# A change to a kernel

A Trainium2 kernel in raw Bass. Each change is traced through the code before it is run; then its result is given, and at the end why.

## The inputs

From the reference program:

~~~python
kernel_name = 'mk_adaln_ffn_d2_seqx_r2_8f540e'
~~~

The reference program's inputs, by name, type and shape:

~~~text
x: float32 [4, 1024, 1024]
fside_BxSxS_0: float32 [4, 1024, 1024]
cond_512: float32 [4, 256]
L0_cond_w: float32 [1024]
L0_cond_u: float32 [1024]
L0_ffn_weight: float32 [1024, 1024]
L0_ffn_scale_weight: float32 [1024]
L0_ffn_bias: float32 [1024]
L1_cond_w: float32 [1024]
L1_cond_u: float32 [1024]
L1_ffn_norm_w: float32 [1024]
L1_ffn_router_w: float32 [32, 1024]
L1_ffn_w1: float32 [32, 1024, 1024]
L1_ffn_w2: float32 [32, 512, 1024]
L1_ffn_sg: float32 [1024, 1024]
L1_ffn_su: float32 [1024, 1024]
L1_ffn_sd: float32 [1024, 1024]
~~~

## The kernel

This version passes the check below. Parts that the changes do not touch are left out, as marked.

~~~python
import concourse.bass as bass
from concourse import mybir
from contextlib import ExitStack
import numpy as np
BATCH, SEQ, CH, COND = 4, 1024, 1024, 256
EXPERTS, TOPK, INNER = 32, 4, 512
SHARED = 1024
P = 128
CB = CH // P
TOK = BATCH * SEQ
TT = TOK // P
BLOCKS = BATCH * CB
# ... lines 13 to 17 left out
UNITS_PER_HALF = BLOCKS // HALVES
# ... lines 19 to 23 left out
PUTS = 4
# ... lines 25 to 41 left out
def adaln_moe(nc, x_t, side_t, cond, w_all, u_all, lin_sb, norm_w, router_t, shared_w, expert_w, out):
# ... lines 43 to 46 left out
    ratio_dram = nc.dram_tensor("ratio_dram", (BLOCKS * P, SEQ), f32).ap()
    gated_dram = nc.dram_tensor("gated_dram", (BLOCKS * P, SEQ), f32).ap()
# ... lines 49 to 52 left out
    with ctx:
# ... lines 54 to 77 left out
        work = sb("work", part0 + 11 * HALF)
        K, X, EK, EKV, W, F, G, N = (work[:, i * SEQ:(i + 1) * SEQ] for i in range(8))
        side_of, x_of = (K, X), (X, K)
# ... lines 81 to 91 left out
        RESET, LG, CAND, INCL, SPARE = K, X, EK, F, G
        HOT = [b.bitcast(bf16)[:, i * SEQ:(i + 1) * SEQ] for b in (EKV, W) for i in range(2)]
# ... lines 94 to 105 left out
        decay = sb("decay", 2 * BLOCKS)
        uu = sb("uu", 2 * BLOCKS)
        open_part, past, edge, cap, low = (sb(name, 2 * BLOCKS) for name in ("open_part", "past", "edge", "cap", "low"))
# ... lines 109 to 115 left out
        before = sb("before", P, bf16)
# ... lines 117 to 119 left out
        neg_gain = sb("neg_gain", BLOCKS)
# ... lines 121 to 132 left out
        for name in (
            "k_in x_in ramp consts_in cond_in kc ek ekv euk h_fwd h_edge h_bwd h_all den g_ln g_inv nf n_edge nb "
# ... lines 135 to 138 left out
            "fill_set fill_out add_idx_set apart entry_ready listed_in slots_in cols_set w_hi w_lo w1_read w2_read "
# ... lines 140 to 154 left out
        def apart(eng):
            eng.sem_inc(s["apart"], 1)
        def wait(eng, name, value):
            if not (isinstance(value, int) and value <= 0):
                eng.wait_ge(s[name], value)
# ... lines 160 to 167 left out
        def final(h, which=HALVES - 1):
# ... lines 169 to 202 left out
        def with_halves(eng, unit, fill, tail, alone, weights=lambda: None):
            with eng.Fori(0, UNITS_PER_HALF - 1) as v:
                for par in range(2):
                    unit(2 * v + par, par, lambda i: alone(2 * v + par, i))
# ... lines 207 to 225 left out
        def _(sp):
# ... lines 227 to 236 left out
            def load_piece(h, k, step):
                for j in range(2):
                    wait(sp, "chunk" if j == 0 else "product", h * STEPS + (k - SLOTS + 1))
# ... lines 240 to 248 left out
            def load_cl(h, c):
                rows, cols = half_rows(h, c)
                if c < 2:
                    wait(sp, "c1", (h - 1) * CB + (CB - 2 + c + 1))
                else:
                    wait(sp, "c_lo", h * CB + (c - 1))
# ... lines 255 to 265 left out
            def load_xl(h, o):
                rows, cols = half_rows(h, o)
                wait(sp, "res", h * CB + (o - 1))
# ... lines 269 to 298 left out
            def unit(u, par, fill):
# ... lines 300 to 321 left out
                if isinstance(u, int) and u == 2 * UNITS_PER_HALF - 1:
                    return
                if i == 4:
                    load_raw(u + 1, 0)
                    load_raw(u + 1, 1)
                if i == 7:
                    load_raw(u + 1, 2)
                    load_raw(u + 1, 3)
            def weights():
                for m in range(4):
                    sp.wait_ge(split_sem[m], 8 * 16 + 1)
                for k, i in first_half[:AHEAD]:
                    load_piece(0, k, i)
            sp.wait_ge(s["prep"], 1)
            sp.dma_start(K, side_t[0:P, :]).then_inc(s["k_in"], 16)
            sp.wait_ge(s["gated"], 1)
            sp.dma_start(X, x_t[0:P, :]).then_inc(s["x_in"], 16)
            for m in range(4):
                load_raw(0, m)
            with_halves(sp, unit, fill, tail, alone, weights)
            def load_weights(j):
                for q in range(GROUPS):
                    sp.wait_ge(s["w_lo"], (j - 1) * PIECES + (2 * q + 3 if q < 4 else q + 6))
                    sp.dma_start(stage[:, q * GC:(q + 1) * GC],
                                 expert_w[ds((j * GROUPS + q) * P, P), :]).then_inc(w_in[q], 16)
            load_weights(1)
            with sp.Fori(2, EXPERTS) as j:
                load_weights(j)
        @block.gpsimd
        def _(pool):
            pool.memset(ident[:, :], 0.0).then_inc(s["masks"], 1)
            pool.memset(allb[:, :], 1.0).then_inc(s["masks"], 1)
            pool.memset(before[:, :], 1.0).then_inc(s["masks"], 1)
            pool.memset(ones[:, :], 1.0).then_inc(s["masks"], 1)
            pool.wait_ge(s["masks"], 4)
            pool.affine_select(out=ident[:, :], in_=ident[:, :], compare_op=ALU.not_equal, fill=1.0,
                               base=0, pattern=[[-1, P]], channel_multiplier=1).then_inc(s["masks"], 1)
            pool.affine_select(out=before[:, :], in_=before[:, :], compare_op=ALU.is_gt, fill=0.0,
                               base=0, pattern=[[1, P]], channel_multiplier=-1).then_inc(s["masks"], 1)
            pool.memset(neg_ident, 0.0).then_inc(s["masks"], 1)
            pool.wait_ge(s["masks"], 7)
            pool.affine_select(out=neg_ident, in_=neg_ident, compare_op=ALU.not_equal, fill=-1.0,
                               base=0, pattern=[[-1, P]], channel_multiplier=1).then_inc(s["masks"], 1)
            pool.iota(ramp[:, :], pattern=[[1, EXPERTS]], base=0, channel_multiplier=0).then_inc(s["ramp"], 1)
            pool.memset(no_slots, 0).then_inc(s["fill_set"], 1)
            pool.wait_ge(s["fill_set"], 1)
            pool.iota(no_slots.rearrange("p (c w) -> p c w", w=2)[:, :, 0], pattern=[[0, COLUMNS]],
                      base=TOK, channel_multiplier=1).then_inc(s["fill_set"], 1)
            pool.wait_ge(s["fill_set"], 2)
            pool.dma_start(slots_dram.rearrange("(p c) w -> p (c w)", p=P), no_slots).then_inc(s["fill_out"], 16)
            def gather_rows(g):
                at = pool.value_load(cols[0:1, ds(g, 1)], min_val=0, max_val=COLUMNS - 1)
                pool.tensor_copy(listed[:, ds(g * 2, 2)], slots[:, ds(at * 2, 2)]).then_inc(s["listed_in"], 1)
                pool.tensor_copy(row_idx[:, :], slots[:, ds(at * 2, 1)]).then_inc(s["row_idx_set"], 1)
                pool.wait_ge(s["listed_in"], g + 1)
                pool.wait_ge(s["row_idx_set"], g + 1)
                apart(pool)
                pool.indirect_dma_start(hx, None, rows_dram[:, :],
                                        bass.IndirectOffsetOnAxis(row_idx[:, :].bitcast(u32), 0)).then_inc(s["rows_in"], 16)
            def add_rows(g):
                pool.wait_ge(s["y_hi"], g + 2)
                pool.wait_ge(s["y_lo"], g + 2)
                pool.wait_ge(s["y_out"], 16 * (g + 1))
                pool.tensor_copy(add_idx[:, :], listed[:, ds(g * 2, 1)]).then_inc(s["add_idx_set"], 1)
                pool.wait_ge(s["add_idx_set"], g + 1)
                apart(pool)
                pool.indirect_dma_start(out[:, :], bass.IndirectOffsetOnAxis(add_idx[:, :].bitcast(u32), 0),
                                        y, None, compute_op=ALU.add).then_inc(s["y_out"], 16)
            def put_entries(t):
                par = t % PUTS
                if t >= PUTS:
                    pool.wait_ge(put_sem[par], t // PUTS * (16 * TOPK))
                for k in range(TOPK):
                    apart(pool)
                    pool.indirect_dma_start(slots_dram[:, :],
                                            bass.IndirectOffsetOnAxis(where[:, t * TOPK + k:t * TOPK + k + 1].bitcast(u32), 0),
                                            entry[:, 2 * (t * TOPK + k):2 * (t * TOPK + k) + 2], None).then_inc(put_sem[par], 16)
            def clip(u, par):
                pool.wait_ge(s["k_in"], (u + 1) * 16)
                wait(pool, "h_fwd", u * 2)
# ... lines 402 to 411 stand in the diff
            pool.iota(entry.rearrange("p (t k w) -> p t k w", k=TOPK, w=2)[:, :, :, 0],
                      pattern=[[P, TT], [0, TOPK]], base=0, channel_multiplier=1).then_inc(s["ramp"], 1)
            pool.iota(listed[:, 0:LIST_TILES], pattern=[[1, LIST_TILES]], base=0, channel_multiplier=0).then_inc(s["ramp"], 1)
            pool.wait_ge(s["ramp"], 3)
            pool.wait_ge(s["fill_out"], 16)
            pool.wait_ge(s["entry_ready"], 1)
            for t in range(EARLY):
                put_entries(t)
            pool.wait_ge(s["entry_ready"], 2)
            for t in range(EARLY, TT):
                put_entries(t)
            for q in range(PUTS):
                pool.wait_ge(put_sem[q], 16 * (TT // PUTS * TOPK))
            pool.wait_ge(s["res"], HALVES * CB)
            pool.dma_start(slots, slots_dram.rearrange("(p c) w -> p (c w)", p=P)).then_inc(s["slots_in"], 16)
            pool.wait_ge(s["zero_out"], 16)
            pool.wait_ge(s["z_out"], 16 * HALVES)
            pool.wait_ge(s["cols_set"], 1)
            pool.wait_ge(s["slots_in"], 16)
            gather_rows(0)
            pool.wait_ge(s["x_tr"], 1)
            gather_rows(1)
            tiles = pool.value_load(cuts[0:1, EXPERTS - 1:EXPERTS], min_val=EXPERTS - 1, max_val=ROUTED_TILES - 2) + 2
            pool.wait_ge(s["x_tr"], 2)
            gather_rows(2)
            pool.wait_ge(s["o_out"], 16 * HALVES * CB + 1)
            with pool.Fori(1, tiles) as g:
                pool.wait_ge(s["x_tr"], g + 2)
                gather_rows(g + 2)
                add_rows(g - 1)
            add_rows(tiles - 1)
            pool.wait_ge(s["rows_in"], (tiles + 2) * 16)
            pool.wait_ge(s["y_out"], (tiles + 1) * 16)
        @block.scalar
        def _(sc):
            sc.wait_ge(s["prep"], 1)
            sc.activation(tf[:, :], tf[:, :], ACT.Sigmoid).then_inc(s["prep_act"], 1)
            sc.wait_ge(s["cond_in"], 32)
            sc.activation(ww[:, :], ww[:, :], ACT.Exp).then_inc(s["prep_act"], 1)
            sc.wait_ge(s["prep_act"], 2)
            sc.activation(ww[:, :], ww[:, :], ACT.Exp, scale=-1.0).then_inc(s["prep_act"], 1)
            def sigmoid(place, src, steps, n, out_sem, bias=0.0):
                sc.activation(place, src, ACT.Exp, scale=-1.0, bias=bias).then_inc(s[steps], 1)
                sc.wait_ge(s[steps], n * 2 + 1)
                sc.activation(place, place, ACT.Ln, bias=ones[:, 0:1]).then_inc(s[steps], 1)
                sc.wait_ge(s[steps], n * 2 + 2)
                sc.activation(place, place, ACT.Exp, scale=-1.0).then_inc(s[out_sem], 1)
            def side_exp(u):
                sc.wait_ge(s["kc"], u + 1)
                sc.activation(EK, EK, ACT.Exp).then_inc(s["ek"], 1)
            def load_side(u, par):
                sc.wait_ge(s["gated"], u + 1)
                sc.dma_start(side_of[par], side_t[ds(u % BLOCKS * P, P), :]).then_inc(s["k_in"], 16)
            def load_x(u, par):
                sc.wait_ge(s["wv_done"], 2 * u)
                sc.dma_start(x_of[par], x_t[ds(u % BLOCKS * P, P), :]).then_inc(s["x_in"], 16)
            def unit(u, par, fill):
                fill(0)
                def edges(l):
                    at = ds(u + l * BLOCKS, 1)
                    sc.wait_ge(s["h_fwd"], u * 2 + l + 1)
                    apart(sc)
                    sc.activation(edge_in[:, 0:1], F[:, SEQ - 1:SEQ], ACT.Copy, scale=edge[:, at]).then_inc(s["h_edge"], 1)
                    sc.wait_ge(s["nf"], u * 2 + l + 1)
                    apart(sc)
                    sc.activation(edge_in[:, 1:2], G[:, SEQ - 1:SEQ], ACT.Copy, scale=edge[:, at]).then_inc(s["n_edge"], 1)
                def euk(l):
                    if l == 0:
                        sc.wait_ge(s["ratio"], u + 1)
                    else:
                        sc.wait_ge(s["gated_raw"], u + 1)
                    apart(sc)
                    sc.activation(W, side_of[par], ACT.Exp, bias=uu[:, ds(u + l * BLOCKS, 1)]).then_inc(s["euk"], 1)
                def inverse(l):
                    sc.wait_ge(s["den"], u * 2 + l + 1)
                    if l == 0:
                        sc.wait_ge(s["ratio_out"], u * 16 + 1)
                    else:
                        sc.wait_ge(s["gated_out"], (u + 1) * 16 + 1)
                    sc.activation(N, F, ACT.Ln).then_inc(s["g_ln"], 1)
                    if l == 1:
                        load_x(u + 1, 1 - par)
# ... lines 494 to 498 left out
                sigmoid(x_of[par], x_of[par], "sig_steps", u, "sig_x")
# ... lines 500 to 505 left out
                load_side(u + 1, 1 - par)
# ... lines 507 to 534 left out
            def silu(h, j):
                k = CB + 2 * j
                sc.wait_ge(s["product"], h * STEPS + (k + 1))
                wait(sc, "read_out", h * STEPS + k)
                sigmoid(SG, bank(k % 4), "silu_steps", h * CB + j, "silu_sig")
            def act_hi(h, j):
                sc.wait_ge(s["read_out"], scaled_gate(h, j) + 1)
                if j == 0:
                    wait(sc, "product", h * STEPS + CB)
# ... lines 544 to 552 left out
            def fill(h, i, first, prev, next_):
                if prev and i == 0:
                    act_hi(h - 1, CB - 1)
                if not before_all(h):
                    for o in range(CB):
                        if prev and i == step_d(o) + 3:
                            out_copy(h - 1, o)
                        if i == square_step(o):
                            sc.wait_ge(s["c1"], h * CB + (o + 1))
                            wait(sc, "sums", h * CB + o)
                            sc.activation(SQ, C1[o], ACT.Square).then_inc(s["sq"], 1)
                    for o in range(CB):
                        if i == step_l(o) + 1:
                            sc.wait_ge(s["read_out"], x_added(h, o, first))
                            wait(sc, "c1", h * CB + o)
# ... lines 568 to 632 left out
            sc.wait_ge(s["prep_act"], 4)
            sc.preload_act_table_set("natural_log_exp_and_others")
            sc.wait_ge(s["prep"], PREP + 3)
            sc.activation(past[:, :], open_part[:, :], ACT.Ln).then_inc(s["prep_act"], 1)
            sc.wait_ge(s["prep"], PREP + 8)
            side_exp(0)
            with_halves(sc, unit, fill, tail, alone)
            def split_weights(j, q, g):
                sc.wait_ge(s["w1_read"] if q < 4 else s["w2_read"],
                           (g - 1) * 4 + (q + 2) if q < 4 else (g - 1) * 2 + (q - 2))
                for part in parts(q):
                    split_part_hi(j, q, part)
            def silu(g, a):
                sc.wait_ge(s["w1_read"], g * 4 + 2 * a + 3)
                sc.wait_ge(s["a_tr"], g * 2 + 1)
                sc.activation(act[:, a * 256:a * 256 + 256], ps_h[:, a * 512:a * 512 + 256], ACT.Silu).then_inc(s["silu_done"], 1)
            def split_act(g, a):
                sc.wait_ge(s["a_tr"], g * 2 + a + 2)
                sc.activation(ahi[:, a * 256:a * 256 + 256], ps_at[a], ACT.Copy).then_inc(s["a_hi"], 1)
            def weigh(g):
                sc.wait_ge(s["w2_read"], g * 2 + 3)
                sc.wait_ge(s["y_out"], (g + 1) * 16)
                apart(sc)
                sc.activation(y[:, 0:512], ps_y[:, 0:512], ACT.Copy, scale=gain_of(g)).then_inc(s["y_hi"], 1)
            def opening(g):
                silu(g, 0)
                split_x(g + 1)
                silu(g, 1)
            def tile(g, j):
                if not (isinstance(g, int) and g < 2):
                    weigh(g - 2)
                split_act(g - 1, 0)
                split_act(g - 1, 1)
                silu(g, 0)
                split_x(g + 1)
                silu(g, 1)
            def head(g, j):
                for q in range(4):
                    split_weights(j, q, g)
                tile(g, j)
                split_weights(j, 4, g)
                split_weights(j, 5, g)
            def close(g):
                weigh(g - 1)
                split_act(g, 0)
                split_act(g, 1)
                weigh(g)
            expert_loop(sc, opening, head, tile, close)
        @block.vector
        def _(ve):
            ve.wait_ge(s["cond_in"], 32)
            ve.reduce_sum(tf[:, :], work[:, 0:BATCH * COND].rearrange("p (b d) -> p b d", b=BATCH),
                          axis=AX.X).then_inc(s["prep"], 1)
            ve.wait_ge(s["prep_act"], 3)
            ve.tensor_scalar(half_tf[:, :], tf[:, :], 0.5, 0.5, ALU.mult, ALU.add).then_inc(s["prep"], 1)
            for b in range(BATCH):
                ve.tensor_scalar(neg_gain[:, b * CB:(b + 1) * CB], tf[:, b:b + 1].to_broadcast([P, CB]), -0.2, -0.8,
                                 ALU.mult, ALU.add).then_inc(s["prep"], 1)
            ve.wait_ge(s["prep"], 2 + BATCH)
            for l in range(2):
                for b in range(BATCH):
                    ve.tensor_scalar(decay[:, l * BLOCKS + b * CB:l * BLOCKS + (b + 1) * CB], ww[:, l * CB:(l + 1) * CB],
                                     half_tf[:, b:b + 1], None, ALU.mult).then_inc(s["prep"], 1)
            ve.wait_ge(s["prep"], PREP)
            ve.wait_ge(s["consts_in"], 64)
            ve.tensor_scalar(open_part[:, :], decay[:, :], -1.0, 1.0, ALU.mult, ALU.add).then_inc(s["prep"], 1)
            ve.wait_ge(s["prep"], PREP + 1)
            ve.scalar_tensor_tensor(open_part[:, :], decay[:, :], 1.0, open_part[:, :], ALU.add, ALU.mult).then_inc(s["prep"], 1)
            ve.wait_ge(s["prep"], PREP + 2)
            ve.tensor_scalar(open_part[:, :], open_part[:, :], 1e-12, None, ALU.max).then_inc(s["prep"], 1)
            ve.wait_ge(s["prep"], PREP + 3)
            ve.reciprocal(low[:, :], open_part[:, :]).then_inc(s["prep"], 1)
            ve.wait_ge(s["prep"], PREP + 4)
            ve.tensor_tensor(edge[:, :], low[:, :], decay[:, :], ALU.mult).then_inc(s["prep"], 1)
            ve.tensor_scalar(cap[:, :], low[:, :], EXP30, None, ALU.mult).then_inc(s["prep"], 1)
            ve.wait_ge(s["prep"], PREP + 6)
            ve.tensor_scalar(low[:, :], low[:, :], 1e-8, None, ALU.mult).then_inc(s["prep"], 1)
            ve.wait_ge(s["prep_act"], 5)
            ve.tensor_tensor(uu[:, :], uu[:, :], past[:, :], ALU.subtract).then_inc(s["prep"], 1)
            ve.wait_ge(s["prep"], PREP + 8)
# ... lines 713 to 719 stand in the diff
                    at = ds(u + l * BLOCKS, 1)
                    d = decay[:, at].to_broadcast([P, SEQ])
                    ve.tensor_tensor_scan(F, d, EK, 0.0, ALU.mult, ALU.add).then_inc(s["h_fwd"], 1)
                    if l == 0:
                        ve.wait_ge(s["ekv"], u + 1)
                    ve.tensor_tensor_scan(G, d, EKV, 0.0, ALU.mult, ALU.add).then_inc(s["nf"], 1)
                    ve.wait_ge(s["h_fwd"], n + 1)
                    ve.wait_ge(s["h_edge"], n + 1)
                    ve.tensor_tensor_scan(F[:, ::-1], d, F[:, ::-1], edge_in[:, 0:1], ALU.mult, ALU.add).then_inc(s["h_bwd"], 1)
                    fill(4 * l + 1)
                    ve.wait_ge(s["euk"], n + 1)
                    ve.wait_ge(s["h_bwd"], n + 1)
                    ve.scalar_tensor_tensor(F, W, cap[:, at], F, ALU.min, ALU.add).then_inc(s["h_all"], 1)
                    ve.wait_ge(s["h_all"], n + 1)
                    ve.tensor_scalar(F, F, low[:, at], None, ALU.max).then_inc(s["den"], 1)
                    ve.scalar_tensor_tensor(W, W, cap[:, at], side_of[par], ALU.min, ALU.mult).then_inc(s["wv_done"], 1)
                    ve.wait_ge(s["nf"], n + 1)
                    ve.wait_ge(s["n_edge"], n + 1)
                    ve.tensor_tensor_scan(G[:, ::-1], d, G[:, ::-1], edge_in[:, 1:2], ALU.mult, ALU.add).then_inc(s["nb"], 1)
                    fill(4 * l + 2)
                    ve.wait_ge(s["nb"], n + 1)
                    ve.wait_ge(s["wv_done"], n + 1)
                    ve.tensor_tensor(G, G, W, ALU.add).then_inc(s["num"], 1)
                    fill(4 * l + 3)
                    ve.wait_ge(s["num"], n + 2)
                    ve.wait_ge(s["g_inv"], n + 1)
                    ve.wait_ge(s["den"], n + 1)
                    ve.tensor_tensor(W, F, N, ALU.mult).then_inc(s["newton1"], 1)
                    ve.wait_ge(s["newton1"], n + 1)
                    ve.scalar_tensor_tensor(W, W, 2.0, N, ALU.subtract, ALU.mult).then_inc(s["newton2"], 1)
                    ve.wait_ge(s["newton2"], n + 1)
                    ve.scalar_tensor_tensor(N, G, neg_gain[:, ds(u, 1)], W, ALU.mult, ALU.mult)\
                        .then_inc(s["gated_raw"] if l == 0 else s["ratio"], 1)
                    if l == 0:
                        ve.wait_ge(s["gated_raw"], u + 1)
                        ve.wait_ge(s["sig_x"], u + 1)
                        ve.tensor_tensor(N, N, x_of[par], ALU.mult).then_inc(s["gated"], 1)
                        fill(4)
            steps = [0]
            def done(instruction):
                steps[0] += 1
                instruction.then_inc(s["rt"], 1)
                ve.wait_ge(s["rt"], steps[0])
            te = lambda a: a.rearrange("p (t e) -> p t e", e=EXPERTS)
            per_e = lambda a, n: a.rearrange("p (o e) -> p o e", o=1).to_broadcast([P, n, EXPERTS])
            acc3 = acc[:, :].rearrange("p (t e) -> p t e", e=EXPERTS)
            tops3 = tops.rearrange("p (k t) -> p k t", k=TOPK)
            marks3 = marks.rearrange("p (k t) -> p k t", k=TOPK)
            entry4 = entry.bitcast(f32).rearrange("p (t k w) -> p t k w", k=TOPK, w=2)
            tiles_of = lambda t0, t1: slice(t0 * EXPERTS, t1 * EXPERTS)
            def rank(t0, t1, choices):
                n, at = t1 - t0, tiles_of(t0, t1)
                logits, cand = LG[:, at], CAND[:, at]
                by_t = lambda a: a.rearrange("p (t o) -> p t o", o=1).to_broadcast([P, n, EXPERTS])
                if choices[0] == 0:
                    done(ve.tensor_copy(te(logits), acc3[:, t0:t1, :]))
                for k in choices:
                    top, mark, hot = tops[:, k * TT + t0:k * TT + t1], marks[:, k * TT + t0:k * TT + t1], HOT[k][:, at]
                    done(ve.reduce_max(top, te(logits), axis=AX.X))
                    done(ve.tensor_tensor(te(cand), te(logits), by_t(top), ALU.is_equal))
                    done(ve.tensor_tensor(te(cand), te(cand), per_e(rev, n), ALU.mult))
                    done(ve.reduce_max(mark, te(cand), axis=AX.X))
                    done(ve.tensor_tensor(te(hot), te(cand), by_t(mark), ALU.is_equal))
                    done(ve.scalar_tensor_tensor(logits, hot, -1e30, logits, ALU.mult, ALU.add))
            def rank_start():
                ve.wait_ge(s["ratio_out"], 16 * BLOCKS + 1)
                ve.wait_ge(s["ramp"], 1)
                done(ve.tensor_copy(rampf, ramp[:, :]))
                done(ve.tensor_scalar(rev, rampf, -1.0, float(EXPERTS), ALU.mult, ALU.add))
                done(ve.tensor_scalar(ramp128, rampf, float(P), None, ALU.mult))
                done(ve.memset(RESET, 1.0))
                for t0, t1 in ((0, EARLY), (EARLY, TT)):
                    done(ve.memset(RESET[:, tiles_of(t0, t1)].rearrange("p (e t) -> p e t", t=t1 - t0)[:, :, 0:1], 0.0))
            def rank_end(t0, t1):
                n, at = t1 - t0, tiles_of(t0, t1)
                done(ve.tensor_copy(small[:, 0:n], tops[:, t0:t1]))
                ve.tensor_tensor(tops3[:, :, t0:t1], tops3[:, :, t0:t1],
                                 small[:, 0:n].rearrange("p (o t) -> p o t", o=1).to_broadcast([P, TOPK, n]),
                                 ALU.subtract).then_inc(s["rt_mask"], 1)
                done(ve.tensor_tensor(chosen[:, at], HOT[0][:, at], HOT[1][:, at], ALU.add))
# ... lines 800 to 932 left out
            def gated_up(h, j):
# ... lines 934 to 940 left out
                wait(ve, "a_lo_s", h * CB + j)
# ... lines 942 to 948 left out
            def split_z_lo(h, o):
                ve.wait_ge(s["z_hi"], h * CB + (o + 1))
                part = slice(o * HALF, (o + 1) * HALF)
                ve.tensor_tensor(zlo[:, part], Z[o % 2], zhi[:, part].bitcast(f32), ALU.subtract).then_inc(s["z_lo"], 1)
            def split_c_lo(h, c):
                ve.wait_ge(s["c_hi"], h * CB + (c + 1))
                part = slice(c * HALF, (c + 1) * HALF)
                ve.tensor_tensor(clo[:, part], RL[c % 2], chi[:, part].bitcast(f32), ALU.subtract).then_inc(s["c_lo"], 1)
            def down(h, o, k, hk):
                await_product(hk, k)
                if o == 0:
                    ve.wait_ge(s["a_lo_s"], (h + 1) * CB)
                ve.wait_ge(s["o_tr"], h * CB + (o + 1))
                ve.wait_ge(s["res"], h * CB + (o + 1))
                ve.tensor_tensor(OV, bank(k % 4), RES[:, o * HALF:(o + 1) * HALF], ALU.add).then_inc(s["read_out"], 1)
            def normalize(h):
                ve.wait_ge(s["sums"], h * CB + CB)
                ve.tensor_scalar(SQ, SUM_BANK, 1.0 / CH, 1e-6, ALU.mult, ALU.add).then_inc(s["mean"], 1)
                ve.wait_ge(s["r_exp"], h + 1)
                ve.wait_ge(s["mean"], h + 1)
                steps = h * 2
                ve.scalar_tensor_tensor(SG, R, -0.5, R, ALU.mult, ALU.mult).then_inc(s["newton_r"], 1)
                ve.wait_ge(s["newton_r"], steps + 1)
                ve.tensor_tensor(SG, SG, SQ, ALU.mult).then_inc(s["newton_r"], 1)
                ve.wait_ge(s["newton_r"], steps + 2)
                ve.scalar_tensor_tensor(R, SG, 1.5, R, ALU.add, ALU.mult).then_inc(s["r_set"], 1)
                ve.wait_ge(s["r_set"], h + 1)
                for o in range(CB):
                    if o < 2:
                        wait(ve, "l_tr", h)
                    else:
                        ve.wait_ge(s["z_lo"], h * CB + (o - 1))
                        ve.wait_ge(s["logits"], h * CB + (o - 1))
                    ve.scalar_tensor_tensor(Z[o % 2], C1[o], nrm[:, o:o + 1], R, ALU.mult, ALU.mult).then_inc(s["z"], 1)
                    if o:
                        split_z_lo(h, o - 1)
                split_z_lo(h, CB - 1)
            def fill(h, i, first, prev, next_):
                if prev and i == 0:
                    gated_up(h - 1, CB - 1)
                if prev and i == 1:
                    split_act_lo(h - 1, CB - 1)
                if not before_all(h):
                    for o in range(CB):
                        if i == step_l(o) + 2:
                            ve.wait_ge(s["sig1"], h * CB + (o + 1))
                            ve.wait_ge(rl_sem[o % 2], rl_arrived(h, o))
                            ve.tensor_tensor(C1[o], SG, RL[o % 2], ALU.mult).then_inc(s["c1"], 1)
                        if prev and i == step_d(o) + 1:
                            down(h - 1, o, number(step_d(o), False), h)
                        if i == step_l(o) + 1:
                            k = number(step_l(o), first)
                            await_product(h, k)
                            ve.wait_ge(xl_sem[o % 2], (h * (CB // 2) + (o // 2 + 1)) * 16)
                            ve.scalar_tensor_tensor(XL[o % 2], bank(k % 4), lsb[:, o:o + 1], XL[o % 2], ALU.mult, ALU.add)\
                                .then_inc(s["read_out"], 1)
                    for o in range(CB):
                        part = slice(o * HALF, (o + 1) * HALF)
                        if i == step_d(o) + 1:
                            if prev:
                                ve.wait_ge(s["read_out"], summed(h - 1, o))
                            ve.wait_ge(s["c1"], h * CB + (o + 1))
                            ve.scalar_tensor_tensor(RES[:, part], XL[o % 2], lsb[:, CB + o:CB + o + 1], C1[o],
                                                    ALU.add, ALU.add).then_inc(s["res"], 1)
                    if i == 2 * CB:
                        normalize(h)
                    if i == 2 * CB + 2:
                        ve.wait_ge(s["l_tr"], h + 1)
                        ve.tensor_copy(acc[:, ds(h * (HT * EXPERTS), HT * EXPERTS)].rearrange("p (t e) -> p t e", t=HT),
                                       Z_BANK.rearrange("p (t e) -> p t e", t=HT)[:, :, 0:EXPERTS]).then_inc(s["l_acc"], 1)
                    for j in range(CB - 1):
                        if i == step_g(j) + 2:
                            gated_up(h, j)
                        if i == step_g(j) + 3:
                            split_act_lo(h, j)
                if next_:
                    for c in range(CB):
                        if i == STEPS - CB + c:
                            split_c_lo(h + 1, c)
                if final(h, HALVES - 2) and i == 0:
# ... lines 1029 to 1034 stand in the diff
                    route_last(i)
            def tail():
                gated_up(HALVES - 1, CB - 1)
                split_act_lo(HALVES - 1, CB - 1)
                for o in range(CB):
                    split_part_lo(0, o // 2, o % 2)
                    if o == CB - 1:
                        split_x(0)
                    down(HALVES - 1, o, o - CB, HALVES)
                for q in range(4, GROUPS):
                    split_part_lo(0, q, 0)
            def split_part_lo(j, q, i):
                part = parts(q)[i]
                ve.wait_ge(s["w_hi"], j * PIECES + (2 * q + i + 1 if q < 4 else q + 5))
                ve.tensor_tensor(wlo[q][:, part], staged(q, part), whi[q][:, part].bitcast(f32), ALU.subtract).then_inc(s["w_lo"], 1)
            def split_x(g):
                ve.wait_ge(s["x_hi"], g + 1)
                ve.tensor_tensor(xlo, ps_xt[:, :], xhi.bitcast(f32), ALU.subtract).then_inc(s["x_lo"], 1)
            ve.wait_ge(s["masks"], 8)
            with_halves(ve, unit, fill, tail, lambda u, i: None)
            def split_weights(j, q):
                for i in range(len(parts(q))):
                    split_part_lo(j, q, i)
            def gate_up(g, a):
                ve.wait_ge(s["silu_done"], g * 2 + a + 1)
                part = act[:, a * 256:a * 256 + 256]
                ve.tensor_tensor(part, ps_h[:, a * 512 + 256:a * 512 + 512], part, ALU.mult).then_inc(s["act_done"], 1)
            def split_act(g, a):
                ve.wait_ge(s["a_hi"], g * 2 + a + 1)
                ve.tensor_tensor(alo[:, a * 256:a * 256 + 256], ps_at[a], ahi[:, a * 256:a * 256 + 256].bitcast(f32),
                                 ALU.subtract).then_inc(s["a_lo"], 1)
            def weigh(g):
                ve.wait_ge(s["w2_read"], g * 2 + 3)
                ve.wait_ge(s["y_out"], (g + 1) * 16)
                ve.tensor_scalar(y[:, 512:1024], ps_y[:, 512:1024], gain_of(g), None, ALU.mult).then_inc(s["y_lo"], 1)
            def opening(g):
                gate_up(g, 0)
                split_x(g + 1)
                gate_up(g, 1)
            def tile(g, j):
                if not (isinstance(g, int) and g < 2):
                    weigh(g - 2)
                split_act(g - 1, 0)
                split_act(g - 1, 1)
                gate_up(g, 0)
                split_x(g + 1)
                gate_up(g, 1)
            def head(g, j):
                for q in range(4):
                    split_weights(j, q)
                tile(g, j)
                split_weights(j, 4)
                split_weights(j, 5)
            def close(g):
                weigh(g - 1)
                split_act(g, 0)
                split_act(g, 1)
                weigh(g)
            expert_loop(ve, opening, head, tile, close)
        @block.tensor
        def _(pe):
            pe.wait_ge(s["masks"], 8)
            pe.wait_ge(s["consts_in"], 64)
            with pe.Fori(0, 2 * UNITS_PER_HALF) as u:
                for m in range(4):
                    pe.wait_ge(s["split_hi"], u * 4 + (m + 1))
                    pe.wait_ge(s["split_lo"], u * 4 + (m + 1))
                    for j in range(2):
                        part = slice(j * HALF, (j + 1) * HALF)
                        pe.matmul(ps[m % 2][:, part], ident[:, :], raw_w[m][:, part], start=True, stop=False)
                        last = pe.matmul(ps[m % 2][:, part], neg_ident,
                                         split_w[m][:, 2 * j * HALF:(2 * j + 1) * HALF].bitcast(f32), start=False, stop=True)
                    last.then_inc(s["split_pe"], 1)
            pe.wait_ge(s["split_lo"], 2 * UNITS_PER_HALF * 4 + 2)
            def product(h, k, hi, lo, ready, at):
                wait(pe, "read_out", h * STEPS + (k - 3))
                for j in range(2):
                    pe.wait_ge(piece_sem[k % SLOTS][j], arrived(h, k))
                    chunk = piece[k % SLOTS][j]
                    for c in range(CB // 2 * j, CB // 2 * (j + 1)):
# ... lines 1115 to 1123 left out
            def square_sums(h, o):
                pe.wait_ge(s["sq"], h * CB + (o + 1))
                if o == 0:
                    wait(pe, "mean", h)
# ... lines 1128 to 1130 left out
            def by_token(h, o):
                pe.wait_ge(s["z"], h * CB + (o + 1))
                wait(pe, "z_copy", h * CB + o)
                if o == 0:
                    wait(pe, "l_acc", h)
                    wait(pe, "l_copy", h)
# ... lines 1137 to 1228 left out
            def transpose_act(g, a):
                pe.wait_ge(s["act_done"], g * 2 + a + 2)
                wait(pe, "a_lo", (g - 1) * 2 + a + 1)
# ... lines 1232 to 1289 left out
def kernel(x, fside_BxSxS_0, cond_512, L0_cond_w, L0_cond_u, L0_ffn_weight, L0_ffn_scale_weight, L0_ffn_bias,
# ... lines 1291 to 1296 left out
    blocks = lambda v: np.ascontiguousarray(a(v).transpose(0, 2, 1)).reshape(BLOCKS * P, SEQ)
# ... lines 1298 to 1325 left out
~~~

## The check

Each version is built for the chip and then run in the instruction-level simulator with its race detector on. The run must end, and the outputs must be finite and agree with the reference within bounds. A version can fail by a data race, a semaphore race, a deadlock, NaN or inf, wrong values, a read of memory that it has not written, or a refusal by the build. The simulator fills memory that was never written with NaN and refuses most reads of bytes that still belong to an earlier tile.

## Change 1, to the kernel above

~~~diff
--- before.py
+++ after.py
@@ -402,10 +402,18 @@
                 wait(pool, "ekv", u)
                 apart(pool)
                 pool.tensor_scalar(EK, side_of[par], 30.0, None, ALU.min).then_inc(s["kc"], 1)
+            def weigh_key(u, par):
+                pool.wait_ge(s["ek"], u + 1)
+                wait(pool, "nf", u * 2)
+                apart(pool)
+                pool.tensor_tensor(EKV, EK, side_of[par], ALU.mult).then_inc(s["ekv"], 1)
             clip(0, 0)
+            weigh_key(0, 0)
             with pool.Fori(0, BLOCKS // 2) as v:
                 clip(2 * v + 1, 1)
+                weigh_key(2 * v + 1, 1)
                 clip(2 * v + 2, 0)
+                weigh_key(2 * v + 2, 0)
             pool.wait_ge(s["zero_set"], 1)
             pool.dma_start(out[TOK:TOK + P, :], SPARE).then_inc(s["y_out"], 16)
             pool.wait_ge(s["rt_mask"], 1)
@@ -713,7 +721,6 @@
             def unit(u, par, fill):
                 fill(0)
                 ve.wait_ge(s["ek"], u + 1)
-                ve.tensor_tensor(EKV, EK, side_of[par], ALU.mult).then_inc(s["ekv"], 1)
                 ve.wait_ge(s["ratio"], u + 1)
                 for l in range(2):
                     n = u * 2 + l
@@ -1029,6 +1036,7 @@
                     ve.memset(SPARE, 0.0).then_inc(s["zero_set"], 1)
                     ve.wait_ge(s["ek"], BLOCKS + 1)
                     ve.wait_ge(s["x_in"], 16 * (BLOCKS + 1))
+                    ve.wait_ge(s["ekv"], BLOCKS + 1)
                 if final(h, HALVES - 2):
                     route_early(i)
                 if final(h):
~~~

### Trace

1. Hunks in order.
 - Hunk 1 (gpsimd): new `weigh_key(u, par)` waits `ek` >= u+1 and `nf` >= 2u, then writes EKV from EK and `side_of[par]` and increments `ekv`. It is called after each `clip`.
 - Hunk 2 (vector): the same product leaves `unit`, along with its `ekv` increment. The line `ve.wait_ge(s["ekv"], u + 1)` stays.
 - Hunk 3 (vector): `ve.wait_ge(s["ekv"], BLOCKS + 1)` before routing.

2. Operand legality. EK, EKV, K and X are slices of SBUF `work`, and no PSUM is involved. An fp32 `tensor_tensor` multiply is elementwise work that the Pool engine can run, though the Trainium skill's GPSIMD reference gives such work to Vector, Pool being slower. Each Q7 core touches only its own 16 partitions. `weigh_key` reads EK after the scalar `Exp` through `ek`, so no unsynchronised Pool-to-Pool read arises. Shapes are all [P, SEQ].

3. Counts. BLOCKS = 4*8 = 32. The gpsimd calls are u=0 with par 0, then v=0 gives u=1 (par 1) and u=2 (par 0), v=7 gives 15 and 16, and v=15 gives 31 and 32. That makes 33 increments of `ekv`, all from one engine. Vector's unit u waits u+1: unit 0 waits 1, unit 16 waits 17, unit 31 waits 32. The last wait, BLOCKS+1 = 33, is met by `weigh_key(32, 0)`. No other printed increment remains, and the `par` values match vector's 2v+par pairing.

4. Is EKV overwritten while a scan reads it? The readers are `tensor_tensor_scan(G, d, EKV, ...)` for l=0 and l=1, each with `.then_inc(s["nf"], 1)`. After unit u-1 the total is 2u. `weigh_key(1)` waits 2, `weigh_key(16)` waits 32 and `weigh_key(32)` waits 64. The scalar's `nf` wait of u*2+l+1 confirms a start at zero. Each write therefore follows both earlier reads.

5. Is EKV ready at both scans? At l=0 the `ekv` wait stands just before the G scan. At l=1 the same queue has already passed it, and EKV cannot change before `nf` reaches 2(u+1).

6. Does `clip(u+1)` overwrite EK too early? It waits `h_fwd` >= 2(u+1), covering both F scans of unit u, and `ekv` >= u+1, which is now the completion of Pool's own read of EK. For u=0 that means 2 and 1. Both readers are covered.

7. Can the side buffer be reloaded under Pool's read? `load_x(u+1, 1-par)` writes `x_of[1-par]`, which is `side_of[par]`, and waits `wv_done` >= 2(u+1). The second `wv_done` of unit u is issued on vector after its `ekv` u+1 wait, so the read has completed by then. For u=0: `ekv` 1, then `wv_done` 2, then the DMA into K. `load_side(u+1, ...)` writes the other buffer. The arrival of the side data is ordered before the read by `pool.wait_ge(s["k_in"], (u + 1) * 16)` in the preceding `clip`.

8. Start-up. Could Pool write EKV while the prologue still uses `work`? `weigh_key(0)` needs `ek` 1. `side_exp(0)` follows the scalar's `prep` PREP+8 wait, so it also comes after the vector preparation. The old write sat behind the same preparation. The printed prologue on vector uses only work[:, 0:1024], which is K.

9. Is there a cycle? Pool now blocks at `weigh_key(0)` until the scalar runs `side_exp(0)`. That needs `kc` 1, already issued by `clip(0)`, and vector preparation, which needs nothing from a later Pool instruction; `masks` are earlier on the queue. Later, `weigh_key(u+1)` needs both G scans of unit u, which need only `weigh_key(u)`, G being free and the F scans. `clip(u+1)` needs `load_side(u+1)`, which waits on `gated` from unit u. That comes after the scans and needs no later Pool work. At the end, `weigh_key(32)` needs `nf` 64 from unit 31 and `ek` 33, which vector already awaited in the passing code. The chain advances.

10. Routing reuses K as RESET, EK as CAND and EKV inside HOT. Could these writes meet `weigh_key(32)`, which reads K and EK and writes EKV? Hunk 3's wait for 33 precedes `route_early(i)` on the same queue, so it closes all three. The `memset(SPARE, ...)` before it touches G only, which `weigh_key` does not use. The interior of `route_early` is left out, but it follows the wait.

11. Semaphore ordering. `ekv` has one incrementing engine, and `weigh_key(u+1)` sits behind `nf` values that vector produces after its own `ekv` wait. No foreign increment can meet a wait. `apart` is never waited on in the printed lines. Values keep the same fp32 product, so no numeric shift is expected.

12. Weighing: no fault found. The riskiest access is the trailing `weigh_key(32, 0)` against routing's reuse of K, EK and EKV, closed by `ve.wait_ge(s["ekv"], BLOCKS + 1)`. Next is Pool's read of the side buffer against `load_x`, closed by `wv_done` through vector's `ekv` wait. The forecast is a pass.

Verdict before the run: it passes the check (chance of passing: 91 in 100).

### Result

The version passed the check. It also gave the right result on a Trainium2 chip.

## Why change 1 passed

A near version failed with a data race:

~~~text
RaceCondition: Single-core race (core 0)
WRITE(work) without proper synchronization with prior op READ(work) which is Pool instruction #83, but this WRITE is only synchronized with Pool instructions through #82.
Prior Instruction I-1553 :  PL TensorTensor out=[dt.float32@work_set+3072:[[17920, 128], [1, 1024]]] in=[dt.float32@work_set+2048:[[17920, 128], [1, 1024]], dt.float32@work_set:[[17920, 128], [1, 1024]]] op=AluOpType.mult  update:S[ekv]++1
Current Instruction I-6339 : DVE Memset wait:S[rt]>=3 out=[dt.float32@work_set:[[17920, 128], [1, 1024]]] mode=Const constant=1065353216  update:S[rt]++1
  Fil
~~~

From that version to this one:

~~~diff
--- before.py
+++ after.py
@@ -1037,4 +1037,5 @@
                     ve.wait_ge(s["ek"], BLOCKS + 1)
                     ve.wait_ge(s["x_in"], 16 * (BLOCKS + 1))
+                    ve.wait_ge(s["ekv"], BLOCKS + 1)
                 if final(h, HALVES - 2):
                     route_early(i)
~~~

The riskiest place is the trailing `weigh_key(2 * v + 2, 0)` at v=15. It is `weigh_key(32, 0)`: it reads EK and K and writes EKV for a unit that vector never runs. Units 0 to 31 wait only up to `ekv` 32, so no unit orders routing after the 33rd product.

Routing then reuses the same bytes: RESET is K, CAND is EK, and two HOT slices lie in EKV. The added `ve.wait_ge(s["ekv"], BLOCKS + 1)` waits for 33, on the queue that issues the routing writes.

The near version lacks only that line. Its message names a Pool multiply reading `work_set+2048` (EK) and `work_set` (K), update `ekv`, against a DVE Memset of `work_set`. The constant 1065353216 is 1.0, so this is `memset(RESET, 1.0)`. Sync reaching only Pool #82 fits the `ek` 33 wait, which covers the last `clip` (likely #82) but not #83. The rule, from the message, is that a write must be ordered after the prior read.

Before the change the product ran on vector itself, for units 0 to 31 only. Pool's last access to K and EK was `clip(32)`, covered by `ek` 33.

Inside the loop, EKV is held by `nf` 2u, EK by `h_fwd` 2u and `ekv` u, and the side buffer by `wv_done`.

The trace in hindsight. The forecast was right. Step 10 decided it, together with the count of 33 in step 3.

Step 9 is false where it says the `gated` increment "comes after the scans": `gated` is raised in the l == 0 part of unit u, before the l=1 scans. It is also too narrow where it says that both G scans "need only `weigh_key(u)`, G being free and the F scans": the l=1 G scan stands on the vector queue behind the whole l=0 part, which waits for `h_edge`, `euk`, `n_edge`, `g_inv` and `sig_x` from the scalar engine. The no-cycle conclusion survives, because the printed waits of the l=0 part need no later Pool work.

Step 10 noted that the interior of `route_early` is left out; its conclusion needs only that the wait comes first on the queue. Step 8 leans on preparation lines that are partly left out.

The result settles the doubts about the start-up order, the cycle and the legality of the Pool multiply; the chip run gave the right values as well.

To carry over. When a per-unit product moves to another engine whose loop runs one unit further than the consumer's, check that the extra trip's reads and writes are waited for before its buffers are reused.
